# A change to a kernel

A Trainium2 kernel in raw Bass. Each change is traced through the code before it is run; then its result is given, and at the end why.

## The inputs

From the reference program:

~~~python
kernel_name = 'mk_xattn_seq_d4_seqx_r4_6c9fbd'
~~~

The reference program's inputs, by name, type and shape:

~~~text
x: float32 [16, 128, 512]
ctx_2048: float32 [16, 128, 512]
mask_1x1xSxS2_fc1: float32 [1, 1, 128, 128]
mask_Bx1xSxS2_ff1: float32 [16, 1, 128, 128]
mask_Bx1xSxS2_ff0: float32 [16, 1, 128, 128]
mask_BxS2_ik0: int32 [16, 128]
L0_xattn_ln1_s: float32 [512]
L0_xattn_ln1_b: float32 [512]
L0_xattn_w_qkv: float32 [512, 1536]
L0_xattn_b_qkv: float32 [1536]
L0_xattn_w_ao: float32 [512, 512]
L0_xattn_b_ao: float32 [512]
L0_xattn_ln2_s: float32 [512]
L0_xattn_ln2_b: float32 [512]
L0_xattn_w_q: float32 [512, 512]
L0_xattn_b_q: float32 [512]
L0_xattn_w_kv: float32 [512, 1024]
L0_xattn_b_kv: float32 [1024]
L0_xattn_w_co: float32 [512, 512]
L0_xattn_b_co: float32 [512]
L0_xattn_ln3_s: float32 [512]
L0_xattn_ln3_b: float32 [512]
L0_xattn_w1: float32 [512, 2048]
L0_xattn_b1: float32 [2048]
L0_xattn_w2: float32 [2048, 512]
L0_xattn_b2: float32 [512]
L1_xattn_Wq: float32 [512, 512]
L1_xattn_bq: float32 [512]
L1_xattn_Wk: float32 [512, 128]
L1_xattn_bk: float32 [128]
L1_xattn_Wv: float32 [512, 128]
L1_xattn_bv: float32 [128]
L1_xattn_Wo: float32 [512, 512]
L1_xattn_bo: float32 [512]
L1_xattn_gamma: float32 [512]
L1_xattn_beta: float32 [512]
L2_xattn_ln1_w: float32 [512]
L2_xattn_ln1_b: float32 [512]
L2_xattn_ln2_w: float32 [512]
L2_xattn_ln2_b: float32 [512]
L2_xattn_maa_x: float32 [512]
L2_xattn_maa_w1: float32 [512, 160]
L2_xattn_maa_w2: float32 [5, 32, 512]
L2_xattn_maa_stack: float32 [1, 5, 512]
L2_xattn_time_decay: float32 [512]
L2_xattn_td_w1: float32 [512, 64]
L2_xattn_td_w2: float32 [64, 512]
L2_xattn_u: float32 [32, 16, 1]
L2_xattn_Wr: float32 [512, 512]
L2_xattn_Wk: float32 [512, 512]
L2_xattn_Wv: float32 [512, 512]
L2_xattn_Wg: float32 [512, 512]
L2_xattn_Wo: float32 [512, 512]
L2_xattn_gn_w: float32 [512]
L2_xattn_gn_b: float32 [512]
L2_xattn_ffn_maa_k: float32 [512]
L2_xattn_ffn_maa_r: float32 [512]
L2_xattn_Wfk: float32 [512, 512]
L2_xattn_Wfr: float32 [512, 512]
L2_xattn_Wfv: float32 [512, 512]
L3_xattn_q_w: float32 [512, 512]
L3_xattn_q_b: float32 [512]
L3_xattn_kv_w: float32 [512, 1024]
L3_xattn_kv_b: float32 [1024]
L3_xattn_out_w: float32 [512, 512]
L3_xattn_out_b: float32 [512]
L3_xattn_postnorm_w: float32 [512]
L3_xattn_mlp_w1: float32 [512, 2048]
L3_xattn_mlp_b1: float32 [2048]
L3_xattn_mlp_w2: float32 [2048, 512]
L3_xattn_mlp_b2: float32 [512]
~~~

## The kernel

This version passes the check below. Parts that the changes do not touch are left out, as marked.

~~~python
from contextlib import ExitStack
import numpy as np
import concourse.bass as bass
from concourse import mybir
F32 = mybir.dt.float32
I32 = mybir.dt.int32
ALU = mybir.AluOpType
ACT = mybir.ActivationFunctionType
AX = mybir.AxisListType
B = 16
T = 128
D = 512
C = D // 128
# ... lines 14 to 16 left out
BANK = 512
HID = 4 * D
HC = HID // 128
DM = 32
NMIX = 5
DD = 64
HS = 16
NHR = D // HS
HPT = 128 // HS
# ... lines 26 to 33 left out
def wait_count(engine, sem, count):
    if not isinstance(count, int) or count > 0:
        engine.wait_ge(sem, count)
# ... lines 37 to 41 left out
        self.full = [sem(f"{name}_full{b}") for b in range(len(banks))]
# ... lines 43 to 45 left out
    def bank(self, item):
        return self.banks[self.index(item)]
    def full_sem(self, item):
        return self.full[self.index(item)]
    def free_sem(self, item):
        return self.free[self.index(item)]
# ... lines 52 to 65 left out
        for bank, uses in need.items():
# ... lines 67 to 106 left out
def bcast(ap, shape, axis):
    return ap.unsqueeze(axis).to_broadcast(shape)
# ... lines 109 to 130 left out
def attention_phase(nc, cfg, const, x_in, x_out, ctx_t, mask, weights, own_weights, next_weights):
    kind = cfg["kind"]
# ... lines 133 to 135 left out
    KB = NK // 128
# ... lines 137 to 143 left out
    HP = HU // PARTS
    scale = cfg["scale"]
    Wq, Wk, Wv, Wo = weights
    ident, minus_half = const["ident"], const["minus_half"]
    vec, row = const["vec"], const["row"]
# ... lines 149 to 161 left out
    with ExitStack() as stack:
        def sb(name, shape, dt=F32):
            return stack.enter_context(nc.sbuf_tensor(f"{kind}_{name}", shape, dt))
        def ps(name, shape):
            return stack.enter_context(nc.psum_tensor(f"{kind}_{name}", shape, F32))
        sem = Semaphores(nc, kind, stack)
# ... lines 168 to 183 left out
        S = sb("scores", [128, 2, 16, 128])
# ... lines 185 to 202 left out
        stored = sem("stored")
# ... lines 204 to 216 left out
        y_done = sem("y_done")
# ... lines 218 to 379 left out
        def _(dve):
# ... lines 381 to 423 left out
            def body(it, last=False):
# ... lines 425 to 435 left out
                def values(n):
                    dve.wait_ge(pj.full_sem(("v", n)), pj.uses_with(it, ("v", n)))
                    bank = pj.bank(("v", n))
                    if grouped:
                        dst, src = v[:, n, 0, :], bank[:, 0:128]
                    else:
                        dst, src = v[:, n // KB, n % KB, :], bank[:, :]
                    nc.vector.tensor_copy(dst, src).then_inc(pj.free_sem(("v", n)), 1)
                def scale_and_mask(u):
# ... lines 445 to 447 left out
                    if latent:
                        dve.wait_ge(bias_done, it * 2 + k + 1)
                        out = out.rearrange("p (a kb) t -> p a (kb t)", kb=2)
                        src = sc[:, :, :].rearrange("p r (i t) -> p (r i) t", i=2)
# ... lines 452 to 541 left out
        def _(pe):
# ... lines 543 to 584 left out
            def body(it, last=False):
                def begin(item):
                    wait_count(pe, pj.free_sem(item), pj.uses_before(it, item))
# ... lines 588 to 687 left out
def mlp_phase(nc, cfg, const, x_in, x_out, x_res, weights, own_weights, next_weights):
    name, rms = cfg["name"], cfg["rms"]
    W1, W2 = weights
    ident, minus_half, vec, row = const["ident"], const["minus_half"], const["vec"], const["row"]
    with ExitStack() as stack:
        def sb(n, shape):
            return stack.enter_context(nc.sbuf_tensor(f"{name}_{n}", shape, F32))
        sem = Semaphores(nc, name, stack)
# ... lines 696 to 712 left out
        stored = sem("stored")
# ... lines 714 to 718 left out
        def _(sp):
            def load(it, after=None):
                seq = sequences(sp, it)
# ... lines 722 to 728 left out
            def store(it):
                seq = sequences(sp, it)
# ... lines 731 to 742 left out
        def _(pool):
# ... lines 744 to 757 left out
        def _(act):
# ... lines 759 to 780 left out
        def _(dve):
            def normalise(it):
# ... lines 783 to 787 left out
                for k in range(SL):
# ... lines 789 to 793 left out
                    else:
                        nc.vector.tensor_scalar(xn[:, k, :], x[:, k, :], stats[:, k, 6:7], rstd[:, k, :],
                                                ALU.subtract, ALU.mult).then_inc(xn_done, 1)
            def body(it, last=False):
                if not last:
                    normalise(it + 1)
                for k in range(SL):
                    dve.wait_ge(po.full_sem(("out", k)), po.uses_with(it, ("out", k)))
                    dve.wait_ge(xres_done, it * 2 + k + 1)
                    wait_count(dve, stored, it * 32)
# ... lines 804 to 808 left out
        def _(pe):
# ... lines 810 to 844 left out
def recurrence_phase(nc, const, x_in, x_out, ctx, state_t, weights, own_weights, next_weights):
    W, maa_w1, maa_w2a, maa_w2b, td_w1, td_w2 = weights
# ... lines 847 to 853 stand in the diff
            return stack.enter_context(nc.sbuf_tensor(f"rec_{n}", shape, dt))
        def ps(n, shape):
            return stack.enter_context(nc.psum_tensor(f"rec_{n}", shape, F32))
        sem = Semaphores(nc, "rec", stack)
# ... lines 858 to 866 left out
        t_a = sb("t_a", [128, T])
# ... lines 868 to 876 stand in the diff
        v_t = sb("v_t", [128, SL, C, T])
        v_tok = sb("v_tok", [128, SL, D])
        g2 = sb("g2", [128, SL, D])
# ... lines 880 to 888 stand in the diff
        rstd2 = sb("rstd2", [128, 1])
        touched2 = sb("touched2", [128, 1])
        small = sb("small", [128, 4, NHR])
        og = sb("og", [128, D])
        tmp = sb("tmp", [128, D])
        og_t = sb("og_t", [128, C, T])
        x1 = sb("x1", [128, D])
        xb_t = sb("xb_t", [128, C, T + 1])
# ... lines 897 to 907 stand in the diff
                  [(w, k) for k in range(SL) for w in ("g", "vt", "c")])
        pb = Ring("rec_back", sem, [ps(f"back{i}", [128, BANK]) for i in range(2)],
# ... lines 910 to 912 left out
        s0_loaded = [sem(f"s0_loaded{k}") for k in range(SL)]
# ... lines 914 to 920 stand in the diff
# ... lines 921 to 930 left out
# ... lines 931 to 940 stand in the diff
        gn_aff = sem("gn_aff")
        og_done = sem("og_done")
        ffn_done = sem("ffn_done")
        kk_done = sem("kk_done")
        y_done = sem("y_done")
# ... lines 946 to 959 left out
        def full(engine, ring, s, item):
            engine.wait_ge(ring.full_sem((item, s.k)), ring.uses_with(s.it, (item, s.k)))
        def freed(engine, ring, s, items):
# ... lines 963 to 969 stand in the diff
                sp.dma_start(x[:, :], x_in[seq]).then_inc(x_loaded, 16)
                wait_count(sp, first_done, s.n)
                sp.dma_start(st1[:, :], state_t[seq][:, 1, :]).then_inc(st1_loaded, 16)
            def load_middle(s):
                seq = sp_index(s)
                wait_count(sp, a_first, (s.n - 1) * NU)
                sp.dma_start(s0[:, s.k, :, :], ctx[seq]).then_inc(s0_loaded[s.k], 16)
            def load_back(s):
                seq = sp_index(s)
                if s.n_before is not None:
                    freed(sp, pb, s.n_before, ["o"])
                sp.dma_start(xr[:, :], x_in[seq]).then_inc(xr_loaded, 16)
                wait_count(sp, first2_done, s.n)
                sp.dma_start(st0[:, :], state_t[seq][:, 0, :]).then_inc(st0_loaded, 16)
            def sp_index(s):
                return s.n if isinstance(s.n, int) else sp.snap(s.n)
# ... lines 986 to 992 stand in the diff
                    after = Sequence(front.it, 1) if front.k == 0 else Sequence(front.it + 1, 0)
                    if not (isinstance(after.n, int) and after.n >= B):
                        load_front(after)
# ... lines 996 to 1003 stand in the diff
# ... lines 1004 to 1010 left out
            sp.wait_ge(stored, 16 * B)
        @block.gpsimd
        def _(pool):
# ... lines 1014 to 1016 left out
            def add_rows(s, f):
                at = MIX_AT[f]
# ... lines 1019 to 1022 left out
                elif at == 0:
                    wait_count(pool, pm.full[0], (s.n - 1) * 3 + 1)
                nc.gpsimd.tensor_tensor(xm[at % 2][:, :, :], mixtmp[:, :, :], xa_t[:, :, 1:T + 1], ALU.add)\
# ... lines 1026 to 1036 stand in the diff
                freed(pool, pb, s, ["fk"])
                nc.gpsimd.tensor_tensor(fk_in[:, :, :], fk_in[:, :, :], fk_in[:, :, :], ALU.mult).then_inc(kk_done, 1)
# ... lines 1039 to 1071 left out
        @block.scalar
# ... lines 1073 to 1083 stand in the diff
                wait_count(act, before, count)
                nc.scalar.copy(dst[:, :, 0:1], column[:, :].unsqueeze(2)).then_inc(column_done, 1)
# ... lines 1086 to 1091 left out
            def copy(s, ring, item, dst, func=ACT.Copy, scale=1.0, shape=None):
                full(act, ring, s, item)
                src = ring.bank((item, s.k))[:, :]
                if shape == "chunks":
                    src = src.rearrange("p (c t) -> p c t", c=C)
                nc.scalar.activation(dst, src, func, scale=scale).then_inc(ring.free_sem((item, s.k)), 1)
            def low_rank_tanh(s):
                full(act, pf, s, "mx")
                bank = pf.bank(("mx", s.k))
                nc.scalar.activation(t_a[:, :], bank[:, 0:T], ACT.Tanh).then_inc(tanh_done, 1)
# ... lines 1102 to 1108 stand in the diff
                for c in range(C):
                    last = nc.scalar.activation(e_t[:, s.k, c, :], pf.bank(("z", s.k))[:, c * 128:c * 128 + 128],
                                                ACT.Exp, bias=vec("time_decay", c))
                last.then_inc(pf.free_sem(("z", s.k)), 1)
            def rows_front(s):
                shifted(s, pf, "x", xa_t, "r_ln1_w", "r_ln1_b", st1, st1_loaded, first_done, xm_done, s.n * 5)
            def keys(s):
# ... lines 1116 to 1127 stand in the diff
                copy(s, pm, "vt", v_tok[:, s.k, :])
            def bonus(s):
# ... lines 1130 to 1135 stand in the diff
                shifted(s, pb, "x2", xb_t, "r_ln2_w", "r_ln2_b", st0, st0_loaded, first2_done, ffn_done, s.n * 2)
            def relu(s):
                copy(s, pb, "fk", fk_in[:, :, :], ACT.Relu, shape="chunks")
# ... lines 1139 to 1144 stand in the diff
                    rows_front(front)
# ... lines 1146 to 1148 left out
                if front:
# ... lines 1150 to 1174 stand in the diff
            run_steps(act, step)
        @block.vector
        def _(dve):
# ... lines 1178 to 1182 left out
            def norm_stats(s, rows, tile, dummy, sems):
# ... lines 1184 to 1189 left out
                nc.vector.tensor_scalar(tile[:, 9:10], tile[:, 7:8], 1e-5, None, ALU.add).then_inc(var_done, 1)
            def norm_apply(s, out, rows, tile, scale, scale_done, out_done):
                dve.wait_ge(scale_done, s.n + 1)
                nc.vector.tensor_scalar(out[:, :], rows[:, :], tile[:, 6:7], scale[:, 0:1],
                                        ALU.subtract, ALU.mult).then_inc(out_done, 1)
# ... lines 1195 to 1205 left out
            def mix(s, f):
# ... lines 1207 to 1213 left out
                last.then_inc(pf.free_sem((f"mix{f}", s.k)), 1)
            def bonus_weights(s):
                freed(dve, pf, s, ["k", "r"])
                wait_count(dve, pm.free[0], s.n * 3)
                for c in range(C):
                    last = nc.vector.scalar_tensor_tensor(ruk[:, c, :], k_t[:, s.k, c, :], vec("u", c),
                                                          r_t[:, s.k, c, :], ALU.mult, ALU.mult)
# ... lines 1221 to 1285 stand in the diff
                nc.vector.scalar_tensor_tensor(og[:, :], tmp[:, :], 0.5, g2[:, s.k, :], ALU.mult, ALU.mult)\
                    .then_inc(og_done, 1)
# ... lines 1288 to 1293 stand in the diff
                norm_stats(s, x1, stats2, touched2, back_norm)
# ... lines 1295 to 1304 left out
            def output(s):
                full(dve, pb, s, "fv")
                freed(dve, pb, s, ["fr"])
# ... lines 1308 to 1315 stand in the diff
                if middle:
# ... lines 1317 to 1364 left out
            run_steps(dve, step)
# ... lines 1366 to 1372 stand in the diff
                last.then_inc(ring.full_sem((item, s.k)), 1)
            def transpose(ring, s, item, src):
                for c in range(C):
                    last = nc.tensor.transpose(ring.bank((item, s.k))[:, c * 128:c * 128 + 128], src(c), ident)
                done(ring, s, item, last)
# ... lines 1378 to 1398 left out
            def mix(s, f):
# ... lines 1400 to 1407 left out
                done(pf, s, item, last)
# ... lines 1409 to 1432 stand in the diff
                transpose(pf, s, "x", lambda c: xn[:, c * 128:c * 128 + 128])
            def decay_low(s):
# ... lines 1435 to 1448 stand in the diff
                features(pf, s, w, W[w], mixed(s, f))
# ... lines 1450 to 1455 left out
            def bonus_sums(s):
# ... lines 1457 to 1464 stand in the diff
                pe.wait_ge(og_done, s.n + 1)
# ... lines 1466 to 1481 left out
            def ffn_values(s):
                begin(pb, s, "fv")
# ... lines 1484 to 1510 stand in the diff
                    gated_t(back)
                if front:
                    decay_low(front)
                if middle:
# ... lines 1515 to 1531 stand in the diff
                    sum_heads(middle, 4)
# ... lines 1533 to 1535 left out
                    normed_t(back)
# ... lines 1537 to 1543 stand in the diff
                if front:
# ... lines 1545 to 1551 left out
class WeightLoad:
    def __init__(self, sem, name, pairs, late=()):
        self.loads = [(sem(f"weights_{name}{n}"), dst, src, n in late) for n, (dst, src) in enumerate(pairs)]
    def start(self, engine, late=False):
        for loaded, dst, src, is_late in self.loads:
            if is_late == late:
                engine.dma_start(dst, src).then_inc(loaded, 16)
    def wait(self, engine, which=None):
        for loaded, *_ in self.loads if which is None else [self.loads[which]]:
            engine.wait_ge(loaded, 16)
def build(nc, a, out):
    with ExitStack() as stack:
        def sb(name, shape, dt=F32):
            return stack.enter_context(nc.sbuf_tensor(name, shape, dt))
# ... lines 1566 to 1571 stand in the diff
            width += n
        vectors = sb("vectors", [128, width])
# ... lines 1574 to 1586 stand in the diff
            for n, m in parts:
                out.append(region[:, at:at + n * m].rearrange("p (n m) -> p n m", n=n))
                at += n * m
            return out
# ... lines 1591 to 1595 left out
        rec_names = ["k", "v", "r", "g", "o", "fk", "fr", "fv"]
# ... lines 1597 to 1605 stand in the diff
        rows_load = WeightLoad(sem, "rows", [(rows[:, :, :].rearrange("p n m -> p (n m)"),
# ... lines 1607 to 1609 left out
        memset_done = sem("memset_done")
# ... lines 1611 to 1617 stand in the diff
            @block.gpsimd
            def _(pool):
# ... lines 1620 to 1636 left out
        with nc.sbuf_tensor("F_query_key", [128, 2 * C * D], F32) as F_query_key:
            F_w, F_load = load("F", F_query_key, square[:2], [a["F_wq"], a["F_wk"]])
            W = dict(zip(rec_names, E_w))
# ... lines 1640 to 1648 left out
def layout(i):
    g = {k: np.asarray(v) for k, v in i.items()}
    def w(m):
        return m.reshape(-1, 128, m.shape[1]).transpose(1, 0, 2)
    def cols(v):
        return v.reshape(-1, 128).T
    L0, L1, L2, L3 = (f"L{n}_xattn_" for n in range(4))
# ... lines 1656 to 1658 left out
    ctx = g["ctx_2048"]
# ... lines 1660 to 1673 stand in the diff
    row = {"b_ao": g[L0 + "b_ao"], "b_co": g[L0 + "b_co"], "b2": g[L0 + "b2"], "g_bo": g[L1 + "bo"],
# ... lines 1675 to 1704 stand in the diff
    from concourse.bass_utils import run_bass_kernel_spmd
# ... lines 1706 to 1713 left out
~~~

## The check

Each version is built for the chip and then run in the instruction-level simulator with its race detector on. The run must end, and the outputs must be finite and agree with the reference within bounds. A version can fail by a data race, a semaphore race, a deadlock, NaN or inf, wrong values, a read of memory that it has not written, or a refusal by the build. The simulator fills memory that was never written with NaN and refuses most reads of bytes that still belong to an earlier tile.

## Change 1, to the kernel above

~~~diff
--- before.py
+++ after.py
@@ -847,7 +847,7 @@
     ident, minus_half, vec, row = const["ident"], const["minus_half"], const["vec"], const["row"]
     MIX_AT = {1: 0, 0: 1, 2: 2, 3: 3, 4: 4}
     JH = HS // 2
-    UNITS = [(m, jh) for m in range(C) for jh in range(2)]
+    UNITS = [(m, jh) for jh in range(2) for m in range(C)]
     NU = len(UNITS)
     with ExitStack() as stack:
         def sb(n, shape, dt=F32):
@@ -868,9 +868,8 @@
         t_b = sb("t_b", [DM, T])
         mixtmp = sb("mixtmp", [128, C, T])
         xm = [sb(f"xm{i}", [128, C, T]) for i in range(2)]
-        d_t = sb("d_t", [DD, T])
+        d_t = sb("d_t", [128, T])
         ruk = sb("ruk", [128, C, T])
-        gate = sb("gate", [128, D])
         e_t = sb("e_t", [128, SL, C, T])
         r_t = sb("r_t", [128, SL, C, T])
         k_t = sb("k_t", [128, SL, C, T])
@@ -880,9 +879,9 @@
         c_sb = sb("c_sb", [128, SL, NHR])
         s0 = sb("s0", [128, SL, C, HS])
         decay = [sb(f"decay{i}", [128, JH, T]) for i in range(2)]
-        A = sb("A", [128, JH, T])
-        S = [sb(f"S{i}", [128, JH, T]) for i in range(2)]
-        sel = sb("sel", [128, HS, 128])
+        S = [sb(f"S{i}", [128, JH, T]) for i in range(4)]
+        vb = [sb(f"vb{i}", [128, JH, T]) for i in range(2)]
+        out_heads = sb("out_heads", [128, HS // 4, T])
         xr = sb("xr", [128, D])
         st0 = sb("st0", [128, C])
         stats2 = sb("stats2", [128, 10])
@@ -897,11 +896,9 @@
         sx2_t = sb("sx2_t", [128, C, T])
         fk_in = sb("fk_in", [128, C, T])
         fr_in = sb("fr_in", [128, C, T])
-        y = sb("y", [128, D])
-        vb = ps("vb", [128, JH, T])
         rec_out = ps("rec_out", [128, BANK])
         front_order = ["x", "mx", "mix1", "mix0", "d", "z", "k", "mix2", "mix3", "v", "mix4", "r"]
-        back_order = ["ogt", "o", "x2", "fk", "fr", "fv"]
+        back_order = ["rt", "ogt", "o", "x2", "fk", "fr", "fv"]
         pf = Ring("rec_front", sem, [ps(f"front{i}", [128, BANK]) for i in range(2)],
                   [(w, k) for k in range(SL) for w in front_order])
         pm = Ring("rec_middle", sem, [ps("middle", [128, BANK])],
@@ -914,7 +911,8 @@
         xr_loaded = sem("xr_loaded")
         st0_loaded = sem("st0_loaded")
         stored = sem("stored")
-        sel_loaded = sem("sel_loaded")
+        v_written = sem("v_written")
+        vb_loaded = [sem(f"vb_loaded{i}") for i in range(2)]
         zero_done = sem("zero_done")
         front_norm = (sem("stat_done"), sem("aggr_done"), sem("var_done"))
         back_norm = (sem("stat2_done"), sem("aggr2_done"), sem("var2_done"))
@@ -931,10 +929,10 @@
         decay_done = sem("decay_done")
         a_done = sem("a_done")
         a_first = sem("a_first")
-        vb_full = sem("vb_full")
         scan_done = sem("scan_done")
         prod_done = sem("prod_done")
         reduced = sem("reduced")
+        out_copied = sem("out_copied")
         gn_steps = sem("gn_steps")
         gn_red = sem("gn_red")
         gn_rstd = sem("gn_rstd")
@@ -963,7 +961,22 @@
             ring.wait_free(engine, s.it, read=[(item, s.k) for item in items])
         @block.sync
         def _(sp):
-            sp.dma_start(sel[:, :, :].rearrange("p j q -> p (j q)"), const["sel_dram"]).then_inc(sel_loaded, 16)
+            v_by_head = const["v_by_head"]
+            def sp_value(n):
+                return n if isinstance(n, int) else sp.snap(n)
+            def write_v(s):
+                seq = sp_value(s.n)
+                freed(sp, pf, s, ["v"])
+                sp.dma_start(v_by_head[seq], v_t[:, s.k, :, :].rearrange("p c t -> p (c t)")).then_inc(v_written, 16)
+            def load_v(s, jh):
+                seq = sp_value(s.n)
+                if jh == 0:
+                    sp.wait_ge(v_written, s.n * 16 + 16)
+                else:
+                    wait_count(sp, a_done, (s.n - 1) * NU + 8)
+                heads = v_by_head[seq].rearrange("(h b) x -> h (b x)", b=4)[:, jh * JH * T:(jh + 1) * JH * T]
+                sp.dma_start(vb[jh][:, :, :].rearrange("p j t -> p (j t)"),
+                             heads.unsqueeze(1).to_broadcast([NHR, 4, JH * T])).then_inc(vb_loaded[jh], 16)
             def load_front(s):
                 seq = sp_index(s)
                 wait_count(sp, xn_done, s.n)
@@ -986,7 +999,7 @@
             def store(s):
                 seq = sp_index(s)
                 sp.wait_ge(y_done, s.n + 1)
-                sp.dma_start(x_out[seq], y[:, :]).then_inc(stored, 16)
+                sp.dma_start(x_out[seq], x1[:, :]).then_inc(stored, 16)
             def step(front, middle, back):
                 if front is not None:
                     load_middle(front)
@@ -996,8 +1009,13 @@
                 if middle is not None:
                     middle.n_before = back
                     load_back(middle)
+                if front is not None:
+                    write_v(front)
+                    load_v(front, 0)
                 if back is not None:
                     store(back)
+                if front is not None:
+                    load_v(front, 1)
             load_front(Sequence(0, 0))
             step(Sequence(0, 0), None, None)
             step(Sequence(0, 1), Sequence(0, 0), None)
@@ -1026,11 +1044,11 @@
                     .then_inc(xm_done, 1)
             def multiply_states(s, u):
                 pool.wait_ge(scan_done, s.n * NU + u + 1)
-                nc.gpsimd.tensor_tensor(S[u % 2][:, :, :], S[u % 2][:, :, :],
+                nc.gpsimd.tensor_tensor(S[u % 4][:, :, :], S[u % 4][:, :, :],
                                         bcast(r_t[:, s.k, UNITS[u][0], :], [128, JH, T], 1), ALU.mult)\
                     .then_inc(prod_done, 1)
             def head_rsqrt(s):
-                pool.wait_ge(gn_steps, s.n * 8 + 6)
+                pool.wait_ge(gn_steps, s.n * 7 + 5)
                 nc.gpsimd.tensor_tensor(small[:, 3, :], small[:, 2, :], minus_half[:, 0:NHR], ALU.pow)\
                     .then_inc(gn_rstd, 1)
             def square(s):
@@ -1073,11 +1091,12 @@
         def _(act):
             if next_weights:
                 next_weights.start(act)
-            def make_decay(s, m):
-                wait_count(act, scan_done, s.n * NU + 2 * m - 2)
-                if m == 0:
+            def make_decay(s, u):
+                m, _ = UNITS[u]
+                wait_count(act, scan_done, s.n * NU + u - 1)
+                if u == 0:
                     freed(act, pf, s, ["z"])
-                nc.scalar.activation(decay[m % 2][:, :, 1:T], bcast(e_t[:, s.k, m, 0:T - 1], [128, JH, T - 1], 1),
+                nc.scalar.activation(decay[u % 2][:, :, 1:T], bcast(e_t[:, s.k, m, 0:T - 1], [128, JH, T - 1], 1),
                                      ACT.Exp, scale=-1.0).then_inc(decay_done, 1)
             def shifted(s, ring, item, dst, w, b, column, loaded, column_done, before, count):
                 act.wait_ge(loaded, s.n * 16 + 16)
@@ -1102,7 +1121,7 @@
                 nc.scalar.activation(t_b[:, :], bank[0:DM, T:2 * T], ACT.Tanh).then_inc(pf.free_sem(("mx", s.k)), 1)
             def decay_tanh(s):
                 full(act, pf, s, "d")
-                nc.scalar.activation(d_t[:, :], pf.bank(("d", s.k))[0:DD, 0:T], ACT.Tanh)\
+                nc.scalar.activation(d_t[DD:2 * DD, :], pf.bank(("d", s.k))[DD:2 * DD, 0:T], ACT.Tanh)\
                     .then_inc(pf.free_sem(("d", s.k)), 1)
             def decay_exp(s):
                 full(act, pf, s, "z")
@@ -1116,12 +1135,14 @@
                 wait_count(act, prod_done, (s.n - 1) * NU)
                 copy(s, pf, "k", k_t[:, s.k, :, :], shape="chunks")
             def values(s):
+                wait_count(act, v_written, (s.n - 1) * 16)
                 copy(s, pf, "v", v_t[:, s.k, :, :], shape="chunks")
             def receptance(s):
                 copy(s, pf, "r", r_t[:, s.k, :, :], shape="chunks")
             def gate_tanh_of(s):
                 full(act, pm, s, "g")
-                nc.scalar.activation(gate[:, :], pm.bank(("g", s.k))[:, :], ACT.Tanh, scale=0.5)\
+                wait_count(act, og_done, s.n - 1)
+                nc.scalar.activation(g2[:, s.k, :], pm.bank(("g", s.k))[:, :], ACT.Tanh, scale=0.5)\
                     .then_inc(gate_tanh, 1)
             def value_rows(s):
                 wait_count(act, og_done, s.n - 1)
@@ -1130,6 +1151,9 @@
                 full(act, pm, s, "c")
                 nc.scalar.copy(c_sb[:, s.k, :], pm.bank(("c", s.k))[:, 0:NHR])\
                     .then_inc(pm.free_sem(("c", s.k)), 1)
+            def copy_out(s):
+                act.wait_ge(reduced, s.n * NU + NU)
+                nc.scalar.copy(out_heads[:, :, :].rearrange("p b t -> p (b t)"), rec_out[:, :]).then_inc(out_copied, 1)
             def gated_features(s):
                 copy(s, pb, "ogt", og_t[:, :, :], shape="chunks")
             def rows_back(s):
@@ -1139,6 +1163,8 @@
             def sigmoid_tanh(s):
                 copy(s, pb, "fr", og[:, :], ACT.Tanh, scale=0.5)
             def step(front, middle, back):
+                if back:
+                    copy_out(back)
                 if middle:
                     make_decay(middle, 0)
                 if front:
@@ -1150,25 +1176,33 @@
                     low_rank_tanh(front)
                 if middle:
                     value_rows(middle)
+                    make_decay(middle, 2)
                 if front:
                     decay_tanh(front)
+                if middle:
+                    make_decay(middle, 3)
                 if back:
                     gated_features(back)
                 if front:
                     decay_exp(front)
                 if middle:
-                    make_decay(middle, 2)
+                    make_decay(middle, 4)
                 if front:
                     keys(front)
                 if middle:
-                    make_decay(middle, 3)
+                    make_decay(middle, 5)
+                    make_decay(middle, 6)
+                if front:
+                    values(front)
                 if back:
                     rows_back(back)
+                if middle:
+                    make_decay(middle, 7)
+                if back:
                     relu(back)
                 if middle:
                     bonus(middle)
                 if front:
-                    values(front)
                     receptance(front)
                 if back:
                     sigmoid_tanh(back)
@@ -1221,65 +1255,67 @@
                 last.then_inc(ruk_done, 1)
             def make_gate(s):
                 dve.wait_ge(gate_tanh, s.n + 1)
-                nc.vector.scalar_tensor_tensor(g2[:, s.k, :], gate[:, :], 1.0, pm.bank(("g", s.k))[:, :],
+                nc.vector.scalar_tensor_tensor(g2[:, s.k, :], g2[:, s.k, :], 1.0, pm.bank(("g", s.k))[:, :],
                                                ALU.add, ALU.mult).then_inc(pm.free_sem(("g", s.k)), 1)
             def recur(s, u):
                 m, jh = UNITS[u]
-                dve.wait_ge(vb_full, s.n * NU + u + 1)
+                St = S[u % 4]
+                dve.wait_ge(vb_loaded[jh], s.n * 16 + 16)
                 if u == 0:
                     dve.wait_ge(s0_loaded[s.k], s.it * 16 + 16)
-                wait_count(dve, scan_done, s.n * NU + u)
-                nc.vector.tensor_tensor(A[:, :, 1:T], vb[:, :, 0:T - 1],
+                wait_count(dve, reduced, s.n * NU + u - 3)
+                nc.vector.tensor_tensor(St[:, :, 1:T], vb[jh][:, :, 0:T - 1],
                                         bcast(k_t[:, s.k, m, 0:T - 1], [128, JH, T - 1], 1), ALU.mult)\
                     .then_inc(a_done, 1)
-                nc.vector.tensor_copy(A[:, :, 0:1], s0[:, s.k, m, jh * JH:(jh + 1) * JH].unsqueeze(2))\
+                nc.vector.tensor_copy(St[:, :, 0:1], s0[:, s.k, m, jh * JH:(jh + 1) * JH].unsqueeze(2))\
                     .then_inc(a_first, 1)
                 dve.wait_ge(a_done, s.n * NU + u + 1)
                 dve.wait_ge(a_first, s.n * NU + u + 1)
-                dve.wait_ge(decay_done, s.n * C + m + 1)
-                wait_count(dve, reduced, s.n * NU + u - 1)
-                nc.vector.tensor_tensor_scan(S[u % 2][:, :, :].rearrange("p j t -> p (j t)"),
-                                             decay[m % 2][:, :, :].rearrange("p j t -> p (j t)"),
-                                             A[:, :, :].rearrange("p j t -> p (j t)"), 0.0,
+                dve.wait_ge(decay_done, s.n * NU + u + 1)
+                flat = "p j t -> p (j t)"
+                nc.vector.tensor_tensor_scan(St[:, :, :].rearrange(flat), decay[u % 2][:, :, :].rearrange(flat),
+                                             St[:, :, :].rearrange(flat), 0.0,
                                              ALU.mult, ALU.add).then_inc(scan_done, 1)
             heads = "p (h j) -> p h j"
             def head_mean(s):
-                at = s.n * 8
+                at = s.n * 7
                 freed(dve, pm, s, ["c", "vt"])
-                nc.vector.tensor_tensor(tmp[:, :].rearrange(heads, h=NHR), v_tok[:, s.k, :].rearrange(heads, h=NHR),
-                                        bcast(c_sb[:, s.k, :], [128, NHR, HS], 2), ALU.mult).then_inc(gn_steps, 1)
+                weights = c_sb[:, s.k, :].unsqueeze(1).unsqueeze(3).to_broadcast([128, C, NHR, 4])
+                nc.vector.tensor_tensor(tmp[:, :].rearrange("p (h b c) -> p c h b", h=NHR, b=4),
+                                        v_tok[:, s.k, :].rearrange("p (c h b) -> p c h b", c=C, h=NHR),
+                                        weights, ALU.mult).then_inc(gn_steps, 1)
                 dve.wait_ge(gn_steps, at + 1)
-                dve.wait_ge(reduced, s.n * NU + NU)
-                nc.vector.tensor_tensor(og[:, :].rearrange("p (m h j) -> p m h j", m=C, h=HPT),
-                                        rec_out[:, :].rearrange("p (m j h) -> p m h j", m=C, j=HS),
-                                        tmp[:, :].rearrange("p (m h j) -> p m h j", m=C, h=HPT), ALU.add)\
-                    .then_inc(gn_steps, 1)
-                dve.wait_ge(gn_steps, at + 2)
+                full(dve, pb, s, "rt")
+                nc.vector.tensor_tensor(og[:, :].rearrange("p (h b c) -> p b c h", h=NHR, b=4),
+                                        pb.bank(("rt", s.k))[:, :].rearrange("p (b c h) -> p b c h", b=4, c=C),
+                                        tmp[:, :].rearrange("p (h b c) -> p b c h", h=NHR, b=4), ALU.add)\
+                    .then_inc(pb.free_sem(("rt", s.k)), 1)
+                freed(dve, pb, s, ["rt"])
                 nc.vector.tensor_reduce(out=small[:, 0, :], in_=og[:, :].rearrange(heads, h=NHR),
                                         op=ALU.add, axis=AX.X).then_inc(gn_steps, 1)
-                dve.wait_ge(gn_steps, at + 3)
+                dve.wait_ge(gn_steps, at + 2)
                 nc.vector.scalar_tensor_tensor(og[:, :].rearrange(heads, h=NHR),
                                                bcast(small[:, 0, :], [128, NHR, HS], 2), -1.0 / HS,
                                                og[:, :].rearrange(heads, h=NHR), ALU.mult, ALU.add)\
                     .then_inc(gn_steps, 1)
             def head_variance(s):
-                at = s.n * 8
+                at = s.n * 7
+                dve.wait_ge(gn_steps, at + 3)
+                nc.vector.tensor_tensor(tmp[:, :], og[:, :], og[:, :], ALU.mult).then_inc(gn_steps, 1)
                 dve.wait_ge(gn_steps, at + 4)
-                nc.vector.tensor_tensor(tmp[:, :], og[:, :], og[:, :], ALU.mult).then_inc(gn_steps, 1)
-                dve.wait_ge(gn_steps, at + 5)
                 nc.vector.tensor_reduce(out=small[:, 1, :], in_=tmp[:, :].rearrange(heads, h=NHR),
                                         op=ALU.add, axis=AX.X).then_inc(gn_red, 1)
                 dve.wait_ge(gn_red, s.n + 1)
                 nc.vector.tensor_scalar(small[:, 2, :], small[:, 1, :], 1.0 / HS, 1e-5, ALU.mult, ALU.add)\
                     .then_inc(gn_steps, 1)
             def head_norm(s):
-                at = s.n * 8
+                at = s.n * 7
                 dve.wait_ge(gn_rstd, s.n + 1)
                 nc.vector.tensor_tensor(tmp[:, :].rearrange(heads, h=NHR), og[:, :].rearrange(heads, h=NHR),
                                         bcast(small[:, 3, :], [128, NHR, HS], 2), ALU.mult).then_inc(gn_steps, 1)
+                dve.wait_ge(gn_steps, at + 6)
+                nc.vector.tensor_tensor(tmp[:, :], tmp[:, :], row("gn_w"), ALU.mult).then_inc(gn_steps, 1)
                 dve.wait_ge(gn_steps, at + 7)
-                nc.vector.tensor_tensor(tmp[:, :], tmp[:, :], row("gn_w"), ALU.mult).then_inc(gn_steps, 1)
-                dve.wait_ge(gn_steps, at + 8)
                 nc.vector.tensor_tensor(tmp[:, :], tmp[:, :], row("gn_b"), ALU.add).then_inc(gn_aff, 1)
                 dve.wait_ge(gn_aff, s.n + 1)
                 freed(dve, pm, s, ["g"])
@@ -1288,6 +1324,7 @@
             def residual(s):
                 full(dve, pb, s, "o")
                 dve.wait_ge(xr_loaded, s.n * 16 + 16)
+                wait_count(dve, stored, s.n * 16)
                 nc.vector.tensor_tensor(x1[:, :], pb.bank(("o", s.k))[:, :], xr[:, :], ALU.add)\
                     .then_inc(pb.free_sem(("o", s.k)), 1)
                 freed(dve, pb, s, ["o"])
@@ -1308,8 +1345,7 @@
                 nc.vector.scalar_tensor_tensor(og[:, :], og[:, :], 1.0, pb.bank(("fv", s.k))[:, :], ALU.add, ALU.mult)\
                     .then_inc(pb.free_sem(("fv", s.k)), 1)
                 freed(dve, pb, s, ["fv"])
-                wait_count(dve, stored, s.n * 16)
-                nc.vector.scalar_tensor_tensor(y[:, :], og[:, :], 0.5, x1[:, :], ALU.mult, ALU.add).then_inc(y_done, 1)
+                nc.vector.scalar_tensor_tensor(x1[:, :], og[:, :], 0.5, x1[:, :], ALU.mult, ALU.add).then_inc(y_done, 1)
             def step(front, middle, back):
                 if front:
                     normalise_front(front)
@@ -1366,7 +1402,6 @@
         @block.tensor
         def _(pe):
             own_weights.wait(pe)
-            pe.wait_ge(sel_loaded, 16)
             def begin(ring, s, item, read=()):
                 ring.wait_free(pe, s.it, (item, s.k), [(other, s.k) for other in read])
             def done(ring, s, item, last):
@@ -1409,24 +1444,19 @@
             def mixed(s, f):
                 pe.wait_ge(xm_done, s.n * 5 + MIX_AT[f] + 1)
                 return xm[MIX_AT[f] % 2]
-            def spread_v(s, u):
-                m, jh = UNITS[u]
-                freed(pe, pf, s, ["v"])
-                wait_count(pe, a_done, s.n * NU + u)
-                for j in range(JH):
-                    last = nc.tensor.matmul(vb[:, j, :], sel[:, jh * JH + j, :], v_t[:, s.k, m, :],
-                                            start=True, stop=True)
-                last.then_inc(vb_full, 1)
             def sum_heads(s, u):
                 m, jh = UNITS[u]
                 pe.wait_ge(prod_done, s.n * NU + u + 1)
                 if u == 0:
-                    wait_count(pe, gn_steps, s.n * 8 - 6)
-                for j in range(JH):
-                    col = m * 128 + (jh * JH + j) * HPT
-                    last = nc.tensor.matmul(rec_out[:, col:col + HPT], S[u % 2][:, j, :],
-                                            const["head_mask"], start=True, stop=True)
+                    wait_count(pe, out_copied, s.n)
+                for c in range(C):
+                    last = nc.tensor.matmul(rec_out[32 * c:32 * c + 32, jh * 2 * T:(jh + 1) * 2 * T],
+                                            const["head_sum"], S[u % 4][:, c:JH:4, :], start=m == 0, stop=m == C - 1)
                 last.then_inc(reduced, 1)
+            def states_t(s):
+                begin(pb, s, "rt")
+                pe.wait_ge(out_copied, s.n + 1)
+                transpose(pb, s, "rt", lambda b: out_heads[:, b, :])
             def rows_t(s):
                 begin(pf, s, "x")
                 pe.wait_ge(xn_done, s.n + 1)
@@ -1435,14 +1465,14 @@
                 begin(pf, s, "d")
                 src = mixed(s, 1)
                 for c in range(C):
-                    last = nc.tensor.matmul(pf.bank(("d", s.k))[0:DD, 0:T], td_w1[:, c, :], src[:, c, :],
+                    last = nc.tensor.matmul(pf.bank(("d", s.k))[DD:2 * DD, 0:T], td_w1[:, c, :], src[:, c, :],
                                             start=c == 0, stop=c == C - 1)
                 done(pf, s, "d", last)
             def decay_high(s):
                 begin(pf, s, "z", ["d"])
                 for c in range(C):
                     last = nc.tensor.matmul(pf.bank(("z", s.k))[:, c * T:(c + 1) * T],
-                                            td_w2[0:DD, c * 128:c * 128 + 128], d_t[:, :], start=True, stop=True)
+                                            td_w2[:, c * 128:c * 128 + 128], d_t[DD:2 * DD, :], start=True, stop=True)
                 done(pf, s, "z", last)
             def project(s, w, f):
                 begin(pf, s, w)
@@ -1457,8 +1487,8 @@
                 begin(pm, s, "c")
                 pe.wait_ge(ruk_done, s.n + 1)
                 for m in range(C):
-                    last = nc.tensor.matmul(pm.bank(("c", s.k))[:, m * HPT:(m + 1) * HPT], ruk[:, m, :],
-                                            const["head_mask"], start=True, stop=True)
+                    last = nc.tensor.matmul(pm.bank(("c", s.k))[:, 0:NHR], ruk[:, m, :],
+                                            const["head_sum"], start=m == 0, stop=m == C - 1)
                 done(pm, s, "c", last)
             def gated_t(s):
                 begin(pb, s, "ogt")
@@ -1484,27 +1514,25 @@
                 pe.wait_ge(kk_done, s.n + 1)
                 rows(pb, s, "fv", W["fv"], fk_in)
             def step(front, middle, back):
-                if middle:
-                    spread_v(middle, 0)
                 if back:
                     sum_heads(back, NU - 1)
                 if front:
                     rows_t(front)
                 if middle:
                     gate_rows(middle)
-                    spread_v(middle, 1)
+                if back:
+                    states_t(back)
+                if middle:
                     values_t(middle)
                 if front:
                     low_rank(front)
                 if middle:
-                    spread_v(middle, 2)
                     sum_heads(middle, 0)
                 if front:
                     mix(front, 1)
                 if middle:
                     sum_heads(middle, 1)
                     bonus_sums(middle)
-                    spread_v(middle, 3)
                 if front:
                     mix(front, 0)
                 if back:
@@ -1515,17 +1543,13 @@
                     sum_heads(middle, 2)
                 if front:
                     decay_high(front)
-                if middle:
-                    spread_v(middle, 4)
                 if back:
                     out_rows(back)
                 if front:
                     project(front, "k", 0)
                     mix(front, 2)
                 if middle:
-                    spread_v(middle, 5)
                     sum_heads(middle, 3)
-                    spread_v(middle, 6)
                 if front:
                     mix(front, 3)
                 if middle:
@@ -1537,7 +1561,6 @@
                 if front:
                     mix(front, 4)
                 if middle:
-                    spread_v(middle, 7)
                     sum_heads(middle, 5)
                 if back:
                     ffn_keys(back)
@@ -1566,6 +1589,7 @@
         def sem(name):
             return stack.enter_context(nc.semaphore(name))
         rows_between = [nc.dram_tensor(f"rows_{n}", (B, T, D), F32, kind="Internal").ap() for n in "ABCDEF"]
+        const_v = nc.dram_tensor("v_by_head", (B, 128, C * T), F32, kind="Internal").ap()
         offsets, width = {}, 0
         for name, n in VECTORS:
             offsets[name] = width
@@ -1574,13 +1598,14 @@
         rows = sb("rows", [128, len(ROWS), D])
         ident = sb("ident", [128, 128])
         head_mask = sb("head_mask", [128, HPT])
+        head_sum = sb("head_sum", [128, NHR])
         minus_half = sb("minus_half", [128, NHR])
-        region_a = sb("region_a", [128, 8 * C * D + C * (NMIX * DM + DD) + 3 * D])
+        region_a = sb("region_a", [128, 8 * C * D + C * (NMIX * DM + DD) + 2 * D])
         const = {
             "ident": ident[:, :], "minus_half": minus_half, "head_mask": head_mask[:, :],
             "vec": lambda name, c: vectors[:, offsets[name] + c:offsets[name] + c + 1],
             "row": lambda name: rows[:, ROWS.index(name), :],
-            "sel_dram": a["sel"],
+            "head_sum": head_sum[:, :], "v_by_head": const_v,
         }
         def view(region, parts):
             at, out = 0, []
@@ -1597,9 +1622,9 @@
         A_w = view(region_a, square)
         A_load = WeightLoad(sem, "A", list(zip(A_w, [a[f"A_w{i}"] for i in "qkvo"])), late=range(4))
         C_w, C_load = load("C", region_a, mlp, [a["C_w1"], a["C_w2"]])
-        E_w = view(region_a, [(C, D)] * 8 + [(C, NMIX * DM), (C, DD), (1, D), (1, D), (1, D)])
+        E_w = view(region_a, [(C, D)] * 8 + [(C, NMIX * DM), (C, DD), (1, D), (1, D)])
         E_sources = [a[f"E_w{n}"] for n in rec_names] + [a["maa_w1"], a["td_w1"]]
-        maa_w2a, maa_w2b, td_w2 = E_w[10][:, 0, :], E_w[11][0:DM, 0, :], E_w[12][0:DD, 0, :]
+        maa_w2a, maa_w2b, td_w2 = E_w[10][:, 0, :], E_w[11][0:DM, 0, :], E_w[11][DD:2 * DD, 0, :]
         E_load = WeightLoad(sem, "E", list(zip(E_w[:10], E_sources)) + [
             (maa_w2a, a["maa_w2"][0:128, :]), (maa_w2b, a["maa_w2"][128:160, :]), (td_w2, a["td_w2"])])
         G_w, G_load = load("G", region_a, mlp, [a["G_w1"], a["G_w2"]])
@@ -1611,7 +1636,8 @@
         with nc.Block() as block:
             @block.sync
             def _(sp):
-                pairs = [(vectors[:, :], a["vectors"]), (ident[:, :], a["ident"]), (head_mask[:, :], a["head_mask"])]
+                pairs = [(vectors[:, :], a["vectors"]), (ident[:, :], a["ident"]), (head_mask[:, :], a["head_mask"]),
+                         (head_sum[:, :], a["head_sum"])]
                 for dst, src in pairs:
                     sp.dma_start(dst, src).then_inc(setup, 16)
                 sp.wait_ge(setup, 16 * len(pairs))
@@ -1660,14 +1686,16 @@
     gq = g[L1 + "Wq"].reshape(D, 8, 4, 16).transpose(0, 2, 1, 3).reshape(D, D)
     gbq = g[L1 + "bq"].reshape(8, 4, 16).transpose(1, 0, 2).reshape(D)
     gbv = np.broadcast_to(g[L1 + "bv"].reshape(8, 1, 16), (8, 4, 16)).reshape(D)
+    def quads(m):
+        return m.reshape(*m.shape[:-1], 128, C).swapaxes(-1, -2).reshape(m.shape)
     vec = {
         "ln1_s": g[L0 + "ln1_s"], "ln1_b": g[L0 + "ln1_b"], "b_q0": bqkv[:D], "b_k0": bqkv[D:2 * D], "b_v0": bqkv[2 * D:],
         "ln2_s": g[L0 + "ln2_s"], "ln2_b": g[L0 + "ln2_b"], "b_q1": g[L0 + "b_q"], "b_k1": bkv[:D], "b_v1": bkv[D:],
         "ln3_s": g[L0 + "ln3_s"], "ln3_b": g[L0 + "ln3_b"], "b1": g[L0 + "b1"],
         "g_bq": gbq, "g_bk": g[L1 + "bk"], "g_bv": gbv,
         "r_ln1_w": g[L2 + "ln1_w"], "r_ln1_b": g[L2 + "ln1_b"], "r_ln2_w": g[L2 + "ln2_w"], "r_ln2_b": g[L2 + "ln2_b"],
-        "maa_x": g[L2 + "maa_x"], "maa_stack": g[L2 + "maa_stack"].reshape(-1), "time_decay": g[L2 + "time_decay"],
-        "u": g[L2 + "u"].reshape(-1), "ffn_k": g[L2 + "ffn_maa_k"], "ffn_r": g[L2 + "ffn_maa_r"],
+        "maa_x": g[L2 + "maa_x"], "maa_stack": g[L2 + "maa_stack"].reshape(-1), "time_decay": quads(g[L2 + "time_decay"]),
+        "u": quads(g[L2 + "u"].reshape(-1)), "ffn_k": g[L2 + "ffn_maa_k"], "ffn_r": g[L2 + "ffn_maa_r"],
         "p_bq": g[L3 + "q_b"], "p_bk": pbkv[0::2], "p_bv": pbkv[1::2], "p_norm": g[L3 + "postnorm_w"],
         "p_b1": g[L3 + "mlp_b1"],
     }
@@ -1675,30 +1703,29 @@
            "g_gamma": g[L1 + "gamma"], "g_beta": g[L1 + "beta"], "gn_w": g[L2 + "gn_w"], "gn_b": g[L2 + "gn_b"],
            "p_bo": g[L3 + "out_b"], "p_b2": g[L3 + "mlp_b2"]}
     p = np.arange(128)
-    sel = (p[:, None, None] == (p[None, None, :] // HS) * HS + np.arange(HS)[None, :, None]).astype(np.float32)
     a = {
         "x": g["x"], "ctx_t": ctx.reshape(B, T, C, 128).transpose(0, 3, 2, 1),
         "state_t": ctx[:, 0:2, :].reshape(B, 2, C, 128).transpose(0, 3, 1, 2),
-        "s0": ctx[:, 2:2 + HS, :].reshape(B, C, 128, HS).transpose(0, 2, 1, 3),
+        "s0": ctx[:, 2:2 + HS, :].reshape(B, 128, C, HS),
         "mask_self": g["mask_1x1xSxS2_fc1"].reshape(1, T, T), "mask_cross": g["mask_Bx1xSxS2_ff1"].reshape(B, T, T),
         "mask_group": g["mask_Bx1xSxS2_ff0"].reshape(B, T, T), "key_mask": g["mask_BxS2_ik0"].reshape(B, 1, T),
         "vectors": np.concatenate([cols(vec[n]) for n, _ in VECTORS], axis=1),
         "rows": np.concatenate([row[n] for n in ROWS]).reshape(1, -1),
         "ident": np.eye(128, dtype=np.float32),
         "head_mask": (p[:, None] // HS == np.arange(HPT)[None, :]).astype(np.float32),
-        "sel": sel.reshape(128, HS * 128),
+        "head_sum": (p[:, None] // 4 == np.arange(NHR)[None, :]).astype(np.float32),
         "A_wq": w(qkv[:, :D]), "A_wk": w(qkv[:, D:2 * D]), "A_wv": w(qkv[:, 2 * D:]), "A_wo": w(g[L0 + "w_ao"]),
         "B_wq": w(g[L0 + "w_q"]), "B_wk": w(kv[:, :D]), "B_wv": w(kv[:, D:]), "B_wo": w(g[L0 + "w_co"]),
         "C_w1": w(g[L0 + "w1"]), "C_w2": w(g[L0 + "w2"]),
         "D_wq": w(gq), "D_wk": w(g[L1 + "Wk"]), "D_wv": w(g[L1 + "Wv"]), "D_wo": w(g[L1 + "Wo"]),
         "maa_w1": w(g[L2 + "maa_w1"]), "maa_w2": g[L2 + "maa_w2"].reshape(NMIX * DM, D),
-        "td_w1": w(g[L2 + "td_w1"]), "td_w2": g[L2 + "td_w2"],
+        "td_w1": w(g[L2 + "td_w1"]), "td_w2": quads(g[L2 + "td_w2"]),
         "F_wq": w(g[L3 + "q_w"]), "F_wk": w(pkv[:, 0::2]), "F_wv": w(pkv[:, 1::2]), "F_wo": w(g[L3 + "out_w"]),
         "G_w1": w(g[L3 + "mlp_w1"]), "G_w2": w(g[L3 + "mlp_w2"]),
     }
     for name, key in (("k", "Wk"), ("v", "Wv"), ("r", "Wr"), ("g", "Wg"), ("o", "Wo"),
                       ("fk", "Wfk"), ("fr", "Wfr"), ("fv", "Wfv")):
-        a["E_w" + name] = w(g[L2 + key].T)
+        a["E_w" + name] = w(quads(g[L2 + key].T) if name in "kvr" else g[L2 + key].T)
     return {k: np.ascontiguousarray(v) for k, v in a.items()}
 def kernel(**inputs):
     import concourse.bacc as bacc
~~~

### Trace

1. Inventory in diff order.
- UNITS is now jh-outer.
- d_t is 128 rows. gate, A, sel, y and PSUM vb go. S grows to four buffers; SBUF vb[2] and out_heads arrive. "rt" leads back_order.
- v_written, vb_loaded[2] and out_copied replace sel_loaded and vb_full.
- SP: write_v and load_v go through DRAM v_by_head; store reads x1.
- Pool: S[u % 4], threshold 7n+5.
- ACT: decay per unit, d_t at rows 64:128, values waits, the gate goes into g2, copy_out is new, the order moves.
- DVE: recur works in place; head_mean takes the rt bank; gn_steps counts 7; x1 is written in place.
- PE: spread_v goes, sum_heads accumulates, states_t is new, bonus_sums uses head_sum.
- Host: quads permutation, s0, head_sum, one D fewer in region_a.

2. Do the layouts agree? `quads` puts old feature 4p+c at column 128c+p, so partition p holds head p//4. `s0` reshaped (B,128,C,HS) has the same row 4p+c. k, v, r, u, time_decay and td_w2 are all permuted. The DRAM row order is p, c, t; `(h b) x -> h (b x)` gives offset (4b+c)T+t, so j=4b+c. The broadcast over 4 puts head h on partitions 4h..4h+3. Agreement holds.

3. Output side. In sum_heads, chunk c takes j=c and c+4 within a half, so columns are b=2jh and 2jh+1, each T wide, on partitions 32c+h. Transposing out_heads[:, b, :] gives column 128b+32c+h. DVE reads `(b c h)` and writes `(h b c)`, that is 16h+4b+c, the natural feature. The vt term uses `(c h b)` with p=4h+b, and lands at the same place. c_sb accumulates all four m through head_sum into 32 columns. The permutation is consistent.

4. Does accumulation in rec_out survive two halves in one bank? Each m=0 matmul starts its own 32-partition quadrant. Units 0..3 finish the left 256 columns before unit 4 starts the right 256. The Trainium skill's PSUM page says a start clears bits of the whole bank in the written quadrants but leaves data. The left half receives no later accumulation, so its data stays. With the old jh-inner order this would break; the UNITS line closes it.

5. rec_out reuse: PE at u=0 waits out_copied >= n. copy_out(n) waits reduced >= 8n+8. For n=1 the first write follows the copy of sequence 0. out_heads is overwritten by copy_out(n) after ACT's earlier gated_features(n-1), whose ogt needs og_done, which needs full rt(n-1), hence the transpose reads. Closed.

6. S slots: recur(u) waits reduced >= 8n+u-3. At n=0,u=4 that is 1, the sum of unit 0 in slot 0. At n=1,u=0 it is 5, unit 4 of sequence 0, also slot 0. Pool's product precedes PE's read through prod_done. The A values are written into St; the scan waits on a_done and a_first, and reads each St element as it replaces it at the same address. Scan and pool are ordered by scan_done.

7. decay: make_decay(u) waits scan_done >= 8n+u-1; u=2 needs 1, u=7 needs 6, n=1,u=0 needs 7, each the last scan of that slot. recur waits decay_done >= 8n+u+1, matching one increment per unit. Column 0 keeps its zeroes, since only 1:T is written.

8. vb[0] has no explicit wait on old readers in load_v(s,0). Is it open? write_v waits for the v bank to be freed by values(front), which ACT issues after make_decay(middle,6). That waited scan_done >= 8(n-1)+5, and each scan waited its a_done. So units 0..3 of the previous sequence have read vb[0]. The chain is SP after ACT after DVE; closed. vb[1] waits a_done >= 8(n-1)+8, all units. At n=0 the count is 0 and skipped.

9. DRAM and v_t: the vb load waits v_written >= 16n+16, the full count for the write of this row. values(n) reuses v_t slot n%2 and waits 16(n-1), the write of n-2. The PE transpose of n-2 ended before ACT's value_rows(n-2), in an earlier step. vb_loaded semaphores are per buffer, and a new load follows the old use.

10. gn_steps: product 1, reduction 2, centring 3, square 4, tensor_scalar 5, norm product 6, gn_w 7. Waits are 1, 2, 3, 4, pool 5, 6, 7. The removed wait at+2 after the og addition is replaced by `freed(dve, pb, s, ["rt"])`. The removed PE gn_steps wait is replaced by out_copied.

11. g2: ACT waits og_done >= s.n-1, so head_norm of s.n-2, the last reader of the slot, is done. x1: residual waits stored >= 16n before overwriting; the store waits y_done. The in-place output uses equal addresses. Back ring: 14 entries over two banks; rt(k=1) is entry 7, bank 1, after fr entry 5, and PE issues rt before ogt.

12. Deadlock on SP? In step (front n, middle n-1, back n-2), load_back waits for first2_done of n-2, which ACT reaches after values(n); write_v follows. load_v(n,1) needs all A products of n-1, whose vb halves were loaded in the previous step. store(n-2) needs only loads already issued. No SP cycle. On ACT, make_decay(3) stands behind decay_tanh(front), which needs PE's decay_low after gated_t(back). DVE's step order is left out, so whether recur(middle,3) stands before head_norm(back) cannot be read; no printed line shows a cycle.

13. Hardware rules: M=32 outputs start at 0/32/64/96; td outputs start at 64 with 64 columns; td_w2 and d_t both start at partition 64. td_w2 rows 64:128 do not meet maa_w2b rows 0:32. The output is 256 fp32 columns, within a bank. PSUM: rec_out, two front, one middle, two back make six. SBUF: removed 2048+4096+8192+2048+2048=18432 bytes, added 8192+8192+2048+128=18560, net +128; the total cannot be formed. The vb DMA pairs [128,1024] with [32,4,1024], and the matmul pairs [32,256] with a [128,2,128] operand: equal sizes, different shapes. The Trainium skill does not say whether the builder objects.

14. Weighing: no printed line yields a race or a wrong value. The riskiest new access is the vb[0] load, closed by `wait_count(act, scan_done, s.n * NU + u - 1)` ahead of values. Residual risks are a shape refusal, or a cycle through the unseen DVE order. The forecast is a pass.

Verdict before the run: it passes the check (chance of passing: 79 in 100).

### Result

The version passed the check. It also gave the right result on a Trainium2 chip.

## Why change 1 passed

A near version failed with a data race:

~~~text
RaceCondition: Single-core race (core 0)
WRITE(rec_S0) without proper synchronization with prior op READ(rec_S0) which is PE instruction #5205, but this WRITE is only synchronized with PE instructions through #5204.
Prior Instruction I-7757 :  PE Matmult wait:S[rec_prod_done]>=7 out=[dt.float32@rec_rec_out_set+256:[[512, 32], [1, 256]]] in=[dt.float32@rec_S0_set:[[1024, 128], [512, 2], [1, 128]], dt.float32@head_sum_set:[[32, 128], [1, 32]]] start_tensor_calc=False stop_tensor_calc=False tile_size=(128, 32) tile_position=(0, 0) 
[cut]
~~~

From that version to this one (the hunks that bear on the fault; 15 others are left out):

~~~diff
--- before.py
+++ after.py
@@ -880,5 +880,5 @@
         s0 = sb("s0", [128, SL, C, HS])
         decay = [sb(f"decay{i}", [128, JH, T]) for i in range(2)]
-        S = [sb(f"S{i}", [128, JH, T]) for i in range(3)]
+        S = [sb(f"S{i}", [128, JH, T]) for i in range(4)]
         vb = [sb(f"vb{i}", [128, JH, T]) for i in range(2)]
         out_heads = sb("out_heads", [128, HS // 4, T])
@@ -1041,9 +1045,9 @@
             def multiply_states(s, u):
                 pool.wait_ge(scan_done, s.n * NU + u + 1)
-                nc.gpsimd.tensor_tensor(S[u % 3][:, :, :], S[u % 3][:, :, :],
+                nc.gpsimd.tensor_tensor(S[u % 4][:, :, :], S[u % 4][:, :, :],
                                         bcast(r_t[:, s.k, UNITS[u][0], :], [128, JH, T], 1), ALU.mult)\
                     .then_inc(prod_done, 1)
             def head_rsqrt(s):
-                pool.wait_ge(gn_steps, s.n * 8 + 6)
+                pool.wait_ge(gn_steps, s.n * 7 + 5)
                 nc.gpsimd.tensor_tensor(small[:, 3, :], small[:, 2, :], minus_half[:, 0:NHR], ALU.pow)\
                     .then_inc(gn_rstd, 1)
@@ -1256,9 +1260,9 @@
             def recur(s, u):
                 m, jh = UNITS[u]
-                St = S[u % 3]
+                St = S[u % 4]
                 dve.wait_ge(vb_loaded[jh], s.n * 16 + 16)
                 if u == 0:
                     dve.wait_ge(s0_loaded[s.k], s.it * 16 + 16)
-                wait_count(dve, reduced, s.n * NU + u - 2)
+                wait_count(dve, reduced, s.n * NU + u - 3)
                 nc.vector.tensor_tensor(St[:, :, 1:T], vb[jh][:, :, 0:T - 1],
                                         bcast(k_t[:, s.k, m, 0:T - 1], [128, JH, T - 1], 1), ALU.mult)\
@@ -1343,6 +1346,5 @@
                     .then_inc(pb.free_sem(("fv", s.k)), 1)
                 freed(dve, pb, s, ["fv"])
-                wait_count(dve, stored, s.n * 16)
-                nc.vector.scalar_tensor_tensor(y[:, :], og[:, :], 0.5, x1[:, :], ALU.mult, ALU.add).then_inc(y_done, 1)
+                nc.vector.scalar_tensor_tensor(x1[:, :], og[:, :], 0.5, x1[:, :], ALU.mult, ALU.add).then_inc(y_done, 1)
             def step(front, middle, back):
                 if front:
~~~

The tightest place is reuse of the `S` buffers across a sequence boundary. `recur` writes `St = S[u % 4]` after `wait_count(dve, reduced, s.n * NU + u - 3)`. With NU = 8, a multiple of 4, the slot's previous user is always four units back, and its sum is counted at exactly 8n+u-3. For n=1, u=0 the wait is 5, which covers unit 4, the last user of slot 0.

The near version used `S[u % 3]` with `u - 2`. Within a sequence that is right, but 8 is not a multiple of 3 and `u` restarts. At n=1, u=0 it waited for 6, covering units 0 to 5, while unit 6 was the last user of slot 0 and needed 7. The message fits unit 6 of sequence 0: `rec_S0`, `wait:S[rec_prod_done]>=7`, output offset 256 (jh=1), and neither start nor stop set (m=2). The WRITE is likely `recur` of sequence 1, unit 0; the message does not print it. By the same count u=1 waited for 7 where unit 7 needed 8 (not run separately).

The deciding rule comes from the code: a slot chosen by a per-sequence index and guarded by a running count that takes the slot's previous user to be as many units back as there are slots agrees only if NU is a multiple of the slot count. The message confirms the missing order.

The trace in hindsight. The forecast was right. Step 6 decided it: it tested the boundary, n=1, u=0, where the wait of 5 names unit 4 in slot 0. The last step named the `vb[0]` load as riskiest instead; step 8 closes that through the scan waits on ACT. Step 11's bank numbers rest on the left-out Ring code, step 7's zero column on left-out lines, and step 12 left the DVE order open. The result settles the open shape question and the doubt about a cycle through the DVE order.

To carry over. When a change rotates buffers by an index that restarts each sequence but guards them with a running count that takes the previous user to be as many units back as there are buffers, check the first units of the second sequence, and that the units per sequence are a multiple of the buffer count.
